# A change to a kernel

A Trainium2 kernel in Tile for eight cores. Each change is traced through the code before it is run; then its result is given, and at the end why.

## The reference

~~~python
import numpy as np
import jax
import jax.numpy as jnp
def _softmax(x, axis=-1):
    return jax.nn.softmax(x, axis=axis)
def _gelu(x):
    return jax.nn.gelu(x, approximate=True)
def _silu(x):
    return jax.nn.silu(x)
def _sigmoid(x):
    return jax.nn.sigmoid(x)
def _layernorm(x, axis=-1, eps=1e-05):
    m = jnp.mean(x, axis=axis, keepdims=True)
    v = jnp.var(x, axis=axis, keepdims=True)
    return (x - m) / jnp.sqrt(v + eps)
def _scatter_add(tgt, idx, src, axis=0):
    return tgt.at[idx].add(src)
def _segment_sum(src, seg, n):
    return jax.ops.segment_sum(src, seg, n)
kernel_name = 'mk_adj_preln_d2_adj_r2_fa68f9'
def setup_float32(seed: int=0):
    np.random.seed(seed)
    _w = jnp.asarray
    def _rec_inputs():
        import jax
        import jax.numpy as jnp
        _gk = jax.random.key(0)
        x = 7.34e-05 + 1 * jax.random.normal(jax.random.fold_in(_gk, 1), (16, 512, 256), jnp.float32)
        _a = jax.random.bernoulli(jax.random.fold_in(_gk, 2), 0.03125, (512, 512))
        _a = jnp.logical_or(_a, jnp.swapaxes(_a, -1, -2))
        _a = jnp.logical_or(_a, jnp.eye(512, dtype=bool))
        _af = _a.astype(jnp.float32)
        adj = _af
        return (x, adj)
    x, adj = _rec_inputs()
    def _L0_gnn_setup():
        import jax, jax.numpy as jnp
        import numpy as np
        B, N, D, H = (16, 1025, 256, 8)
        LN_EPS = 1e-05
        def _make_mask(key, n):
            n_proto = n - 1
            adj = jax.random.bernoulli(key, 0.03, (n_proto, n_proto)).astype(jnp.float32)
            adj = jnp.clip(adj + adj.T + jnp.eye(n_proto, dtype=jnp.float32), 0.0, 1.0)
            mask = jnp.zeros((n, n), dtype=jnp.float32)
            mask = mask.at[0, :].set(1.0).at[:, 0].set(1.0)
            mask = mask.at[1:, 1:].set(adj)
            return mask
        key = jax.random.key(0)
        ks = jax.random.split(key, 7)
        s = 1.0 / np.sqrt(D)
        return {'x': jax.random.normal(ks[0], (B, N, D), dtype=jnp.float32), 'w_qkv': jax.random.uniform(ks[1], (D, 3 * D), dtype=jnp.float32, minval=-s, maxval=s), 'w_proj': jax.random.uniform(ks[2], (D, D), dtype=jnp.float32, minval=-s, maxval=s), 'b_proj': jnp.zeros((D,), dtype=jnp.float32), 'ln_gamma': jnp.ones((D,), dtype=jnp.float32), 'ln_beta': jnp.zeros((D,), dtype=jnp.float32), 'attn_mask': _make_mask(ks[3], N)}
    _L0_gnn_all = _L0_gnn_setup()
    _L0_gnn_in = {k: v for k, v in _L0_gnn_all.items() if k in ('w_qkv', 'w_proj', 'b_proj', 'ln_gamma', 'ln_beta')}
    del _L0_gnn_all
    def _L1_gnn_setup():
        import jax, jax.numpy as jnp
        import numpy as np
        B, N, D, H = (4, 1024, 256, 8)
        HD = D // H
        key = jax.random.key(0)
        ks = jax.random.split(key, 10)
        x = jax.random.normal(ks[0], (B, N, D), dtype=jnp.float32)
        adj = (jax.random.uniform(ks[1], (N, N)) < 0.1).astype(jnp.float32)
        s = 1.0 / np.sqrt(D)
        Wq = jax.random.normal(ks[2], (D, D), dtype=jnp.float32) * s
        Wk = jax.random.normal(ks[3], (D, D), dtype=jnp.float32) * s
        Wv = jax.random.normal(ks[4], (D, D), dtype=jnp.float32) * s
        Wo = jax.random.normal(ks[5], (D, D), dtype=jnp.float32) * s
        bq = jnp.zeros((D,), jnp.float32)
        bk = jnp.zeros((D,), jnp.float32)
        bv = jnp.zeros((D,), jnp.float32)
        bo = jnp.zeros((D,), jnp.float32)
        return {'x': x, 'adj': adj, 'Wq': Wq, 'bq': bq, 'Wk': Wk, 'bk': bk, 'Wv': Wv, 'bv': bv, 'Wo': Wo, 'bo': bo}
    _L1_gnn_all = _L1_gnn_setup()
    _L1_gnn_in = {k: v for k, v in _L1_gnn_all.items() if k in ('Wq', 'bq', 'Wk', 'bk', 'Wv', 'bv', 'Wo', 'bo')}
    del _L1_gnn_all
    return {'x': x, 'adj': adj, 'L0_gnn_w_qkv': _L0_gnn_in['w_qkv'], 'L0_gnn_w_proj': _L0_gnn_in['w_proj'], 'L0_gnn_b_proj': _L0_gnn_in['b_proj'], 'L0_gnn_ln_gamma': _L0_gnn_in['ln_gamma'], 'L0_gnn_ln_beta': _L0_gnn_in['ln_beta'], 'L1_gnn_Wq': _L1_gnn_in['Wq'], 'L1_gnn_bq': _L1_gnn_in['bq'], 'L1_gnn_Wk': _L1_gnn_in['Wk'], 'L1_gnn_bk': _L1_gnn_in['bk'], 'L1_gnn_Wv': _L1_gnn_in['Wv'], 'L1_gnn_bv': _L1_gnn_in['bv'], 'L1_gnn_Wo': _L1_gnn_in['Wo'], 'L1_gnn_bo': _L1_gnn_in['bo']}
def reference_float32(x, adj, L0_gnn_w_qkv, L0_gnn_w_proj, L0_gnn_b_proj, L0_gnn_ln_gamma, L0_gnn_ln_beta, L1_gnn_Wq, L1_gnn_bq, L1_gnn_Wk, L1_gnn_bk, L1_gnn_Wv, L1_gnn_bv, L1_gnn_Wo, L1_gnn_bo):
    import jax
    import jax.numpy as jnp
    def _L0_gnn_ref(x, w_qkv, w_proj, b_proj, ln_gamma, ln_beta, attn_mask):
        import jax, jax.numpy as jnp
        import numpy as np
        B, N, D, H = (16, 1025, 256, 8)
        LN_EPS = 1e-05
        def _make_mask(key, n):
            n_proto = n - 1
            adj = jax.random.bernoulli(key, 0.03, (n_proto, n_proto)).astype(jnp.float32)
            adj = jnp.clip(adj + adj.T + jnp.eye(n_proto, dtype=jnp.float32), 0.0, 1.0)
            mask = jnp.zeros((n, n), dtype=jnp.float32)
            mask = mask.at[0, :].set(1.0).at[:, 0].set(1.0)
            mask = mask.at[1:, 1:].set(adj)
            return mask
        b, n, d = x.shape
        hd = d // H
        scale = hd ** (-0.5)
        qkv = (x @ w_qkv).reshape(b, n, 3, H, hd).transpose(2, 0, 3, 1, 4)
        q, k, v = (qkv[0], qkv[1], qkv[2])
        attn = jnp.einsum('bhnd,bhmd->bhnm', q, k) * scale
        attn = jnp.where(attn_mask[None, None] == 0, -jnp.inf, attn)
        attn = jax.nn.softmax(attn, axis=-1)
        o = jnp.einsum('bhnm,bhmd->bhnd', attn, v).transpose(0, 2, 1, 3).reshape(b, n, d)
        o = o @ w_proj + b_proj
        mu = jnp.mean(o, axis=-1, keepdims=True)
        var = jnp.mean(jnp.square(o - mu), axis=-1, keepdims=True)
        ln = (o - mu) * jax.lax.rsqrt(var + LN_EPS) * ln_gamma + ln_beta
        return o + ln
    def _L1_gnn_ref(x, adj, Wq, bq, Wk, bk, Wv, bv, Wo, bo):
        import jax, jax.numpy as jnp
        import numpy as np
        B, N, D, H = (4, 1024, 256, 8)
        HD = D // H
        b, n, d = x.shape
        q = (x @ Wq + bq).reshape(b, n, H, HD)
        k = (x @ Wk + bk).reshape(b, n, H, HD)
        v = (x @ Wv + bv).reshape(b, n, H, HD)
        scores = jnp.einsum('bqhd,bkhd->bhqk', q, k) / jnp.sqrt(jnp.float32(HD))
        scores = scores + (1.0 - adj)[None, None, :, :] * -1000000000.0
        attn = jax.nn.softmax(scores, axis=-1)
        out = jnp.einsum('bhqk,bkhd->bqhd', attn, v).reshape(b, n, d)
        return out @ Wo + bo
    h = jnp.maximum(_layernorm(x, axis=-1), 0.0)
    x = x + _L0_gnn_ref(h, L0_gnn_w_qkv, L0_gnn_w_proj, L0_gnn_b_proj, L0_gnn_ln_gamma, L0_gnn_ln_beta, adj)
    h = jnp.maximum(_layernorm(x, axis=-1), 0.0)
    x = x + _L1_gnn_ref(h, adj, L1_gnn_Wq, L1_gnn_bq, L1_gnn_Wk, L1_gnn_bk, L1_gnn_Wv, L1_gnn_bv, L1_gnn_Wo, L1_gnn_bo)
    return x
_drawn_inputs = setup_float32
def setup_float32(seed=0):
    import zlib
    import numpy as np
    out = dict(_drawn_inputs(seed))
    spreads = {'L0_gnn_b_proj': (0.0, 0.1),
     'L0_gnn_ln_gamma': (1.0, 0.2),
     'L0_gnn_ln_beta': (0.0, 0.1),
     'L1_gnn_bq': (0.0, 0.8),
     'L1_gnn_bk': (0.0, 0.8),
     'L1_gnn_bv': (0.0, 0.1),
     'L1_gnn_bo': (0.0, 0.1)}
    factors = {'L1_gnn_Wq': 4.149, 'L1_gnn_Wk': 3.932}
    for name, (base, spread) in spreads.items():
        noise = np.random.default_rng([zlib.crc32(name.encode()), seed]).standard_normal(out[name].shape)
        drawn = base * np.exp(spread * noise) if base else spread * noise
        out[name] = jnp.asarray(drawn.astype(out[name].dtype))
    for name, factor in factors.items():
        out[name] = (out[name] * factor).astype(out[name].dtype)
    return out
def setup_inputs():
    return {k: jnp.asarray(v).astype(jnp.bfloat16) for k, v in setup_float32(0).items()}
def reference(**inputs):
    out = reference_float32(**{k: v.astype(jnp.float32) for k, v in inputs.items()})
    return jax.tree.map(lambda v: v.astype(jnp.bfloat16), out)
~~~

## The kernel

This version passes the check below.

~~~python
import concourse.bass as bass
import concourse.tile as tile
from concourse import mybir
F32 = mybir.dt.float32
BF16 = mybir.dt.bfloat16
ALU = mybir.AluOpType
AF = mybir.ActivationFunctionType
SCALE = 32.0 ** -0.5
EPS = 1e-5
NEG = -1.0e9
def input_shard_spec():
    return {"x": (("core_a", "core_b", "hbm"), None, None)}
def mask_on_pe(l, b, hf, g, kp):
    return kp == 1 and g == 0
def kernel(tc, ins, outs):
    nc = tc.nc
    out = outs[0]
    with (
        tc.sbuf_pool(name="const", bufs=1) as cp,
        tc.sbuf_pool(name="work", bufs=2) as wp,
        tc.psum_pool(name="ps_s", bufs=2) as ps_s,
        tc.psum_pool(name="ps_o", bufs=2) as ps_o,
        tc.psum_pool(name="ps_m", bufs=2) as ps_m,
    ):
        xs = [cp.tile([128, 4, 256], BF16, name=f"x{b}") for b in range(2)]
        xv = [ins["x"][b].rearrange("(p t) d -> p t d", t=4) for b in range(2)]
        wqkv = cp.tile([128, 2, 768], BF16, name="wqkv")
        adj = cp.tile([128, 4, 512], BF16, name="adj")
        nc.sync.dma_start(out=xs[0][:, 0:2, :], in_=xv[0][:, 0:2, :])
        nc.scalar.dma_start(out=xs[0][:, 2:4, :], in_=xv[0][:, 2:4, :])
        nc.sync.dma_start(out=wqkv[:], in_=ins["L0_gnn_w_qkv"][:].rearrange("(c p) n -> p c n", p=128))
        nc.scalar.dma_start(out=adj[:], in_=ins["adj"][:].rearrange("(p t) d -> p t d", t=4))
        nc.sync.dma_start(out=xs[1][:], in_=xv[1])
        W = {}
        for n in ("L0_gnn_w_proj", "L1_gnn_Wq", "L1_gnn_Wk", "L1_gnn_Wv", "L1_gnn_Wo"):
            W[n] = cp.tile([128, 2, 256], BF16, name="w" + n)
        bc = {}
        for n in ("L0_gnn_b_proj", "L0_gnn_ln_gamma", "L0_gnn_ln_beta", "L1_gnn_bv", "L1_gnn_bo"):
            bc[n] = cp.tile([128, 256], BF16, name="b" + n)
        bcol, braw = {}, {}
        for n in ("L1_gnn_bq", "L1_gnn_bk"):
            braw[n] = cp.tile([128, 2], BF16, name="r" + n)
            bcol[n] = cp.tile([128, 2], F32, name="c" + n)
        def ldw(n):
            nc.sync.dma_start(out=W[n][:], in_=ins[n][:].rearrange("(c p) n -> p c n", p=128))
        def ldb(n):
            nc.sync.dma_start(out=bc[n][:], in_=ins[n][:].unsqueeze(0).broadcast_to([128, 256]))
        ldb("L0_gnn_ln_beta")
        ldw("L0_gnn_w_proj")
        ldb("L0_gnn_b_proj")
        ldb("L0_gnn_ln_gamma")
        for n in ("L1_gnn_Wq", "L1_gnn_Wk", "L1_gnn_Wv"):
            ldw(n)
        for n in ("L1_gnn_bq", "L1_gnn_bk"):
            nc.sync.dma_start(out=braw[n][:], in_=ins[n][:].rearrange("(c p) -> p c", p=128))
        ldb("L1_gnn_bv")
        ldw("L1_gnn_Wo")
        ldb("L1_gnn_bo")
        ident = cp.tile([128, 128], BF16, name="ident")
        nc.gpsimd.memset(ident[:], 0.0)
        nc.gpsimd.affine_select(out=ident[:], in_=ident[:], compare_op=ALU.not_equal, fill=1.0,
                                base=0, pattern=[[-1, 128]], channel_multiplier=1)
        mhalf = cp.tile([128, 4], F32, name="mhalf")
        nc.gpsimd.memset(mhalf[:], -0.5)
        vaug = {}
        for l in range(2):
            for b in range(2):
                vaug[l, b] = cp.tile([128, 4, 8, 33], BF16, name=f"vaug{l}{b}")
                nc.gpsimd.memset(vaug[l, b][:, :, :, 32:33], 1.0)
        for n in ("L1_gnn_bq", "L1_gnn_bk"):
            nc.gpsimd.tensor_copy(bcol[n][:], braw[n][:])
        maskT = cp.tile([128, 4, 512], BF16, name="maskT")
        maskB = cp.tile([128, 4, 512], BF16, name="maskB")
        def masks():
            for kt in range(4):
                mp = ps_m.tile([128, 4, 128], BF16, name="mp", tag="m")
                for t in range(4):
                    nc.tensor.transpose(mp[:, t, :], adj[:, t, :].rearrange("p (a k) -> p a k", k=4)[:, :, kt], ident[:])
                nc.vector.tensor_copy(maskT[:, kt, :], mp[:].rearrange("p t a -> p (t a)"))
                nc.gpsimd.tensor_scalar(maskB[:, kt, :], maskT[:, kt, :], -NEG, NEG, ALU.mult, ALU.add)
        def rstd_of(mv, tag, on_pool=True):
            n = 2
            ve = wp.tile([128, n], F32, name="ve" + tag, tag="ve")
            rstd = wp.tile([128, n], F32, name="rstd" + tag, tag="rstd", bufs=3)
            nc.gpsimd.tensor_scalar(ve[:], mv[:, :, 1], 1.0, EPS, ALU.mult, ALU.add)
            nc.gpsimd.tensor_tensor(rstd[:], ve[:], mhalf[:, 0:n], ALU.pow)
            nmr = wp.tile([128, n], F32, name="nmr" + tag, tag="nmr", bufs=3)
            nc.vector.scalar_tensor_tensor(nmr[:], mv[:, :, 0], -1.0, rstd[:], ALU.mult, ALU.mult)
            return rstd, nmr
        def stats(src, tag):
            mv = wp.tile([128, 2, 2], F32, name="mv" + tag, tag="mv", bufs=3)
            for t in range(2):
                st = wp.tile([128, 6], F32, name="st", tag="st", bufs=4)
                nc.vector.bn_stats(st[:], src[:, t, :])
                nc.vector.bn_aggr(mv[:, t, :], st[:])
            return mv
        class Pro:
            pass
        def pro_half(l, b, X, hf, pr):
            if hf == 0:
                pr.hT = wp.tile([128, 2, 512], BF16, name=f"hT{l}{b}", tag="hT")
            tag = f"{l}{b}{hf}"
            mv = stats(X, tag)
            rstd, nmr = rstd_of(mv, tag)
            h = wp.tile([128, 2, 256], BF16, name="h" + tag, tag="h", bufs=3)
            eng = nc.vector if (l == 0 and b == 0) else nc.gpsimd
            for t in range(2):
                eng.tensor_scalar(h[:, t, :], X[:, t, :], rstd[:, t:t + 1], nmr[:, t:t + 1], ALU.mult, ALU.add)
            hp = ps_m.tile([128, 2, 256], BF16, name="hp", tag="m")
            for t in range(2):
                for c in range(2):
                    nc.tensor.transpose(hp[:, c, t * 128:(t + 1) * 128], h[:, t, c * 128:(c + 1) * 128], ident[:])
            nc.vector.tensor_scalar(pr.hT[:, :, hf * 256:(hf + 1) * 256], hp[:], 0.0, None, ALU.max)
        def pro_v(l, b, hf, pr):
            va = vaug[l, b]
            vp = ps_m.tile([128, 2, 256], F32, name="vp", tag="m")
            for j in range(2):
                t = hf * 2 + j
                for c in range(2):
                    w = wqkv[:, c, 512:768] if l == 0 else W["L1_gnn_Wv"][:, c, :]
                    nc.tensor.matmul(vp[:, j, :], pr.hT[:, c, t * 128:(t + 1) * 128], w, start=(c == 0), stop=(c == 1))
            dst = va[:, 2 * hf:2 * hf + 2, :, 0:32]
            src = vp[:].rearrange("p t (h d) -> p t h d", d=32)
            if l == 0:
                nc.vector.tensor_copy(dst, src)
            else:
                bv = bc["L1_gnn_bv"][:].rearrange("p (h d) -> p h d", d=32).unsqueeze(1).broadcast_to([128, 2, 8, 32])
                nc.vector.tensor_tensor(dst, src, bv, ALU.add)
        def pro_qk(l, b, pr):
            pr.qT = wp.tile([128, 2, 512], BF16, name=f"qT{l}{b}", tag="qT")
            pr.kT = wp.tile([128, 2, 512], BF16, name=f"kT{l}{b}", tag="kT")
            for g in range(2):
                for dst, nm, off in ((pr.qT, "q", 0), (pr.kT, "k", 256)):
                    pp = ps_m.tile([128, 512], F32, name="pp", tag="m")
                    for c in range(2):
                        if l == 0:
                            w = wqkv[:, c, off + g * 128: off + (g + 1) * 128]
                        else:
                            w = W["L1_gnn_W" + nm][:, c, g * 128:(g + 1) * 128]
                        nc.tensor.matmul(pp[:], w, pr.hT[:, c, :], start=(c == 0), stop=(c == 1))
                    if l == 0:
                        if nm == "q":
                            nc.scalar.copy(dst[:, g, :], pp[:])
                        else:
                            nc.vector.tensor_copy(dst[:, g, :], pp[:])
                    else:
                        bia = bcol["L1_gnn_b" + nm][:, g:g + 1]
                        if nm == "q":
                            nc.scalar.activation(dst[:, g, :], pp[:], AF.Identity, bias=bia)
                        else:
                            nc.vector.tensor_scalar(dst[:, g, :], pp[:], bia, None, ALU.add)
        def attn_half(l, b, hf, pr):
            va = vaug[l, b]
            oT = wp.tile([128, 2, 256], BF16, name=f"oT{l}{b}{hf}", tag="oT")
            q0 = hf * 256
            for g in range(2):
                O = ps_o.tile([128, 2, 256], F32, name="O", tag="O")
                for kp in range(2):
                    pe_mask = mask_on_pe(l, b, hf, g, kp)
                    P = wp.tile([128, 4, 2, 256], BF16, name="P", tag="P", bufs=6)
                    mk = maskT[:, 2 * kp:2 * kp + 2, q0:q0 + 256]
                    for hp in range(2):
                        S = ps_s.tile([128, 2, 2, 256], F32, name="S", tag="S")
                        if pe_mask:
                            for j in range(2):
                                nc.tensor.matmul(S[:, j, :, :], ident[:], maskB[:, 2 * kp:2 * kp + 2, q0:q0 + 256],
                                                 start=True, stop=False, skip_group_check=True)
                        for k2 in range(2):
                            kt = kp * 2 + k2
                            for j in range(2):
                                h = hp * 2 + j
                                nc.tensor.matmul(S[:, j, k2, :], pr.kT[32 * h:32 * h + 32, g, kt * 128:(kt + 1) * 128],
                                                 pr.qT[32 * h:32 * h + 32, g, q0:q0 + 256],
                                                 start=(not pe_mask and k2 == 0), stop=True, skip_group_check=True)
                        nc.scalar.activation(P[:, 2 * hp:2 * hp + 2, :, :], S[:], AF.Exp, scale=SCALE)
                    if not pe_mask:
                        nc.vector.tensor_tensor(P[:, 0:3], P[:, 0:3], mk.unsqueeze(1).broadcast_to([128, 3, 2, 256]), ALU.mult)
                        nc.gpsimd.tensor_tensor(P[:, 3], P[:, 3], mk, ALU.mult)
                    for k2 in range(2):
                        kt = kp * 2 + k2
                        for h in range(4):
                            for j in range(2):
                                nc.tensor.matmul(O[:, j, h * 33:(h + 1) * 33], P[:, h, k2, j * 128:(j + 1) * 128],
                                                 va[:, kt, 4 * g + h, :],
                                                 start=(kp == 0 and k2 == 0 and j == 0 and h == 0),
                                                 stop=(kp == 1 and k2 == 1), skip_group_check=True)
                rz = wp.tile([128, 2, 4], F32, name="rz", tag="rz")
                Ov = O[:, :, 0:132].rearrange("p q (h d) -> p q h d", d=33)
                nc.vector.reciprocal(rz[:], Ov[:, :, :, 32])
                osb = wp.tile([128, 2, 128], BF16, name="osb", tag="osb")
                nc.vector.tensor_tensor(osb[:].rearrange("p q (h d) -> p q h d", d=32), Ov[:, :, :, 0:32],
                                        rz[:].unsqueeze(3).broadcast_to([128, 2, 4, 32]), ALU.mult)
                op = ps_m.tile([128, 256], BF16, name="op", tag="m")
                for j in range(2):
                    nc.tensor.transpose(op[:, j * 128:(j + 1) * 128], osb[:, j, :], ident[:])
                nc.vector.tensor_copy(oT[:, g, :], op[:])
            return oT
        def project(oT, w):
            pr = ps_m.tile([128, 2, 256], F32, name="pr", tag="m")
            for j in range(2):
                for c in range(2):
                    nc.tensor.matmul(pr[:, j, :], oT[:, c, j * 128:(j + 1) * 128], w[:, c, :], start=(c == 0), stop=(c == 1))
            return pr
        def b2(t):
            return t[:].unsqueeze(1).broadcast_to([128, 2, 256])
        xb, x1, x1b = {}, {}, {}
        def epi0(b, hf, oT):
            t0 = 2 * hf
            pr = project(oT, W["L0_gnn_w_proj"])
            o = wp.tile([128, 2, 256], F32, name=f"o{b}{hf}", tag="o")
            nc.vector.tensor_tensor(o[:], pr[:], b2(bc["L0_gnn_b_proj"]), ALU.add)
            mv = stats(o, f"e{b}{hf}")
            rstd, nmr = rstd_of(mv, f"e{b}{hf}")
            z = wp.tile([128, 2, 256], BF16, name=f"z{b}{hf}", tag="z")
            xo = wp.tile([128, 2, 256], F32, name=f"xo{b}{hf}", tag="xo")
            X1 = cp.tile([128, 2, 256], F32, name=f"x1_{b}{hf}")
            nc.gpsimd.tensor_tensor(xo[:], o[:], xb[b][:, t0:t0 + 2, :], ALU.add)
            for t in range(2):
                nc.gpsimd.tensor_scalar(z[:, t, :], o[:, t, :], rstd[:, t:t + 1], nmr[:, t:t + 1], ALU.mult, ALU.add)
            nc.vector.tensor_tensor(z[:], z[:], b2(bc["L0_gnn_ln_gamma"]), ALU.mult)
            nc.vector.tensor_tensor(X1[:], z[:], xo[:], ALU.add)
            return X1
        every = {(b, hf): cp.tile([128, 8, 512], BF16, name=f"every{b}{hf}") for b in range(2) for hf in range(2)}
        outv = out[:].rearrange("(r b) (p t) d -> b p r (t d)", b=2, t=4)
        def epi1(b, hf, oT):
            pr = project(oT, W["L1_gnn_Wo"])
            fin = wp.tile([128, 2, 256], BF16, name=f"fin{b}{hf}", tag="fin")
            nc.vector.tensor_tensor(fin[:], pr[:], x1b[b, hf][:], ALU.add)
            ev = every[b, hf]
            with tc.collective(replica_groups=[list(range(8))], shared_outs=[ev[:]], sems=1) as cc:
                (recv,) = cc.sems
                inc = cc.remote_dma_broadcast_einops(ev[:], fin[:].rearrange("p t d -> p (t d)"), remote_sem=recv, repeat="R p f -> S p R f")
                cc.wait_inc(recv, inc, acquire=[ev[:]])
            nc.sync.dma_start(out=outv[b][:, :, hf * 512:(hf + 1) * 512], in_=ev[:])
        def make_xb(b):
            xb[b] = cp.tile([128, 4, 256], F32, name=f"xb{b}")
            nc.gpsimd.tensor_tensor(xb[b][:], xs[b][:], bc["L0_gnn_ln_beta"][:].unsqueeze(1).broadcast_to([128, 4, 256]), ALU.add)
        def make_x1b(b, hf):
            x1b[b, hf] = cp.tile([128, 2, 256], F32, name=f"x1b{b}{hf}")
            nc.gpsimd.tensor_tensor(x1b[b, hf][:], x1[b, hf][:], b2(bc["L1_gnn_bo"]), ALU.add)
        pros = {(l, b): Pro() for l in range(2) for b in range(2)}
        def pro0(b):
            for hf in range(2):
                pro_half(0, b, xs[b][:, 2 * hf:2 * hf + 2, :], hf, pros[0, b])
            pro_qk(0, b, pros[0, b])
            for hf in range(2):
                pro_v(0, b, hf, pros[0, b])
        def layer0(b):
            for hf in range(2):
                oT = attn_half(0, b, hf, pros[0, b])
                x1[b, hf] = epi0(b, hf, oT)
                pro_half(1, b, x1[b, hf], hf, pros[1, b])
                pro_v(1, b, hf, pros[1, b])
            pro_qk(1, b, pros[1, b])
        pro0(0)
        masks()
        make_xb(0)
        make_xb(1)
        pro0(1)
        layer0(0)
        layer0(1)
        for b in range(2):
            for hf in range(2):
                make_x1b(b, hf)
        for b in range(2):
            for hf in range(2):
                oT = attn_half(1, b, hf, pros[1, b])
                epi1(b, hf, oT)
~~~

## The check

Each version is built for the chip and then run in the instruction-level simulator with its race detector on. The run must end, and the outputs must be finite and agree with the reference within bounds. A version can fail by a data race, a semaphore race, a deadlock, NaN or inf, wrong values, a read of memory that it has not written, or a refusal by the build. The simulator fills memory that was never written with NaN and refuses most reads of bytes that still belong to an earlier tile. Tile gives a tile its slot at its first write; tiles of one tag take their slots in the order in which the code first writes them, while other ready work may be reordered; a deadlock over slots is found when the kernel is built. The race detector takes semaphore waits and drains, with what follows from them, as order. Queue order serves between TensorE's matmuls and transposes, except in the row-tile case below; on another engine it does not order a compute instruction's write after an earlier compute instruction's read, whatever the distance. It also counts as data races, when nothing orders them, two engines on one PSUM bank and 32-partition quadrant, reads included; two matmuls from different row tiles of one tiling mode into one bank and quadrant; and two Pool instructions in which different Q7 cores both read or both write the same 16 partitions, the cores being counted from each operand's start partition. A wait on an engine's compute instruction covers its earlier compute instructions. Most reads of SBUF or PSUM bytes last written under another tensor's name are refused, padding included.

## Change 1, to the kernel above

~~~diff
--- before.py
+++ after.py
@@ -3,15 +3,30 @@
 from concourse import mybir
 F32 = mybir.dt.float32
 BF16 = mybir.dt.bfloat16
+NEG = -1.0e9
 ALU = mybir.AluOpType
 AF = mybir.ActivationFunctionType
 SCALE = 32.0 ** -0.5
 EPS = 1e-5
-NEG = -1.0e9
+LAG = 3
 def input_shard_spec():
     return {"x": (("core_a", "core_b", "hbm"), None, None)}
-def mask_on_pe(l, b, hf, g, kp):
-    return kp == 1 and g == 0
+def unit_list():
+    us = []
+    for l in range(2):
+        for b in range(2):
+            for hf in range(2):
+                if (l, b, hf) == (0, 0, 0):
+                    us += [(l, b, hf, g, kp, hp) for kp in range(2) for g in range(2) for hp in range(2)]
+                else:
+                    us += [(l, b, hf, g, kp, hp) for g in range(2) for kp in range(2) for hp in range(2)]
+    return us
+def mask_engine(l, b, hf, i):
+    if l == 0:
+        return "VGVEGVVG"[i]
+    if (b, hf) == (1, 1):
+        return "VGVVGVVV"[i]
+    return "VGVVGVVG"[i]
 def kernel(tc, ins, outs):
     nc = tc.nc
     out = outs[0]
@@ -21,6 +36,7 @@
         tc.psum_pool(name="ps_s", bufs=2) as ps_s,
         tc.psum_pool(name="ps_o", bufs=2) as ps_o,
         tc.psum_pool(name="ps_m", bufs=2) as ps_m,
+        tc.manual_schedule(engines={mybir.EngineType.PE}),
     ):
         xs = [cp.tile([128, 4, 256], BF16, name=f"x{b}") for b in range(2)]
         xv = [ins["x"][b].rearrange("(p t) d -> p t d", t=4) for b in range(2)]
@@ -35,10 +51,10 @@
         for n in ("L0_gnn_w_proj", "L1_gnn_Wq", "L1_gnn_Wk", "L1_gnn_Wv", "L1_gnn_Wo"):
             W[n] = cp.tile([128, 2, 256], BF16, name="w" + n)
         bc = {}
-        for n in ("L0_gnn_b_proj", "L0_gnn_ln_gamma", "L0_gnn_ln_beta", "L1_gnn_bv", "L1_gnn_bo"):
+        for n in ("L0_gnn_b_proj", "L0_gnn_ln_gamma", "L0_gnn_ln_beta", "L1_gnn_bo"):
             bc[n] = cp.tile([128, 256], BF16, name="b" + n)
         bcol, braw = {}, {}
-        for n in ("L1_gnn_bq", "L1_gnn_bk"):
+        for n in ("L1_gnn_bq", "L1_gnn_bk", "L1_gnn_bv"):
             braw[n] = cp.tile([128, 2], BF16, name="r" + n)
             bcol[n] = cp.tile([128, 2], F32, name="c" + n)
         def ldw(n):
@@ -49,220 +65,314 @@
         ldw("L0_gnn_w_proj")
         ldb("L0_gnn_b_proj")
         ldb("L0_gnn_ln_gamma")
-        for n in ("L1_gnn_Wq", "L1_gnn_Wk", "L1_gnn_Wv"):
+        for n in ("L1_gnn_Wv", "L1_gnn_Wk", "L1_gnn_Wq"):
             ldw(n)
-        for n in ("L1_gnn_bq", "L1_gnn_bk"):
+        for n in ("L1_gnn_bq", "L1_gnn_bk", "L1_gnn_bv"):
             nc.sync.dma_start(out=braw[n][:], in_=ins[n][:].rearrange("(c p) -> p c", p=128))
-        ldb("L1_gnn_bv")
         ldw("L1_gnn_Wo")
         ldb("L1_gnn_bo")
         ident = cp.tile([128, 128], BF16, name="ident")
         nc.gpsimd.memset(ident[:], 0.0)
         nc.gpsimd.affine_select(out=ident[:], in_=ident[:], compare_op=ALU.not_equal, fill=1.0,
                                 base=0, pattern=[[-1, 128]], channel_multiplier=1)
-        mhalf = cp.tile([128, 4], F32, name="mhalf")
-        nc.gpsimd.memset(mhalf[:], -0.5)
+        epsc = cp.tile([128, 1], F32, name="epsc")
+        nc.gpsimd.memset(epsc[:], EPS)
+        inv = cp.tile([128, 128], BF16, name="inv")
+        nc.gpsimd.memset(inv[:], 1.0 / 128.0)
         vaug = {}
         for l in range(2):
             for b in range(2):
                 vaug[l, b] = cp.tile([128, 4, 8, 33], BF16, name=f"vaug{l}{b}")
                 nc.gpsimd.memset(vaug[l, b][:, :, :, 32:33], 1.0)
-        for n in ("L1_gnn_bq", "L1_gnn_bk"):
-            nc.gpsimd.tensor_copy(bcol[n][:], braw[n][:])
         maskT = cp.tile([128, 4, 512], BF16, name="maskT")
         maskB = cp.tile([128, 4, 512], BF16, name="maskB")
-        def masks():
+        def masks(hf):
             for kt in range(4):
-                mp = ps_m.tile([128, 4, 128], BF16, name="mp", tag="m")
-                for t in range(4):
-                    nc.tensor.transpose(mp[:, t, :], adj[:, t, :].rearrange("p (a k) -> p a k", k=4)[:, :, kt], ident[:])
-                nc.vector.tensor_copy(maskT[:, kt, :], mp[:].rearrange("p t a -> p (t a)"))
-                nc.gpsimd.tensor_scalar(maskB[:, kt, :], maskT[:, kt, :], -NEG, NEG, ALU.mult, ALU.add)
-        def rstd_of(mv, tag, on_pool=True):
-            n = 2
-            ve = wp.tile([128, n], F32, name="ve" + tag, tag="ve")
-            rstd = wp.tile([128, n], F32, name="rstd" + tag, tag="rstd", bufs=3)
-            nc.gpsimd.tensor_scalar(ve[:], mv[:, :, 1], 1.0, EPS, ALU.mult, ALU.add)
-            nc.gpsimd.tensor_tensor(rstd[:], ve[:], mhalf[:, 0:n], ALU.pow)
-            nmr = wp.tile([128, n], F32, name="nmr" + tag, tag="nmr", bufs=3)
-            nc.vector.scalar_tensor_tensor(nmr[:], mv[:, :, 0], -1.0, rstd[:], ALU.mult, ALU.mult)
-            return rstd, nmr
-        def stats(src, tag):
-            mv = wp.tile([128, 2, 2], F32, name="mv" + tag, tag="mv", bufs=3)
+                mp = ps_m.tile([128, 2, 128], BF16, name="mp", tag="m")
+                for j in range(2):
+                    t = 2 * hf + j
+                    nc.tensor.transpose(mp[:, j, :], adj[:, t, :].rearrange("p (a k) -> p a k", k=4)[:, :, kt], ident[:])
+                nc.vector.tensor_scalar(maskT[:, kt, hf * 256:(hf + 1) * 256],
+                                        mp[:].rearrange("p t a -> p (t a)"), 0.0, None, ALU.not_equal)
+                nc.gpsimd.tensor_scalar(maskB[:, kt, hf * 256:(hf + 1) * 256], maskT[:, kt, hf * 256:(hf + 1) * 256],
+                                        -NEG, NEG, ALU.mult, ALU.add)
+                if kt % 2 == 1:
+                    yield 0
+        def ln_stats(src, tag):
+            mv = wp.tile([128, 2, 2], F32, name="mv" + tag, tag="mv", bufs=4)
             for t in range(2):
                 st = wp.tile([128, 6], F32, name="st", tag="st", bufs=4)
                 nc.vector.bn_stats(st[:], src[:, t, :])
                 nc.vector.bn_aggr(mv[:, t, :], st[:])
-            return mv
+            rstd = wp.tile([128, 2], F32, name="rstd" + tag, tag="rstd", bufs=4)
+            nc.scalar.activation(rstd[:], mv[:, :, 1], AF.Ln, bias=epsc[:])
+            nc.scalar.activation(rstd[:], rstd[:], AF.Exp, scale=-0.5)
+            return mv, rstd
         class Pro:
             pass
-        def pro_half(l, b, X, hf, pr):
-            if hf == 0:
-                pr.hT = wp.tile([128, 2, 512], BF16, name=f"hT{l}{b}", tag="hT")
-            tag = f"{l}{b}{hf}"
-            mv = stats(X, tag)
-            rstd, nmr = rstd_of(mv, tag)
-            h = wp.tile([128, 2, 256], BF16, name="h" + tag, tag="h", bufs=3)
+        pros = {(l, b): Pro() for l in range(2) for b in range(2)}
+        for l in range(2):
+            for b in range(2):
+                pr = pros[l, b]
+                pr.done = set()
+                pr.hT = cp.tile([128, 2, 512], BF16, name=f"hT{l}{b}")
+                pr.qk = cp.tile([128, 2, 2, 512], BF16, name=f"qk{l}{b}")
+        def pro_h(l, b, hf, X):
+            pr = pros[l, b]
+            mv, rstd = ln_stats(X, f"{l}{b}{hf}")
+            h = wp.tile([128, 2, 256], BF16, name=f"h{l}{b}{hf}", tag="h", bufs=3)
             eng = nc.vector if (l == 0 and b == 0) else nc.gpsimd
             for t in range(2):
-                eng.tensor_scalar(h[:, t, :], X[:, t, :], rstd[:, t:t + 1], nmr[:, t:t + 1], ALU.mult, ALU.add)
+                eng.tensor_scalar(h[:, t, :], X[:, t, :], mv[:, t, 0:1], rstd[:, t:t + 1], ALU.subtract, ALU.mult)
+            pr.h = h
+        def pro_hT(l, b, hf):
+            pr = pros[l, b]
             hp = ps_m.tile([128, 2, 256], BF16, name="hp", tag="m")
             for t in range(2):
                 for c in range(2):
-                    nc.tensor.transpose(hp[:, c, t * 128:(t + 1) * 128], h[:, t, c * 128:(c + 1) * 128], ident[:])
+                    nc.tensor.transpose(hp[:, c, t * 128:(t + 1) * 128], pr.h[:, t, c * 128:(c + 1) * 128], ident[:])
             nc.vector.tensor_scalar(pr.hT[:, :, hf * 256:(hf + 1) * 256], hp[:], 0.0, None, ALU.max)
-        def pro_v(l, b, hf, pr):
-            va = vaug[l, b]
+        def pro_qk(l, b, hf, g):
+            pr = pros[l, b]
+            pr.done.add(("qk", hf, g))
+            pp = ps_m.tile([128, 2, 256], F32, name="pp", tag="m")
+            for i, nm in enumerate("qk"):
+                for c in range(2):
+                    if l == 0:
+                        w = wqkv[:, c, i * 256 + g * 128: i * 256 + (g + 1) * 128]
+                    else:
+                        w = W["L1_gnn_W" + nm][:, c, g * 128:(g + 1) * 128]
+                    nc.tensor.matmul(pp[:, i, :], w, pr.hT[:, c, hf * 256:(hf + 1) * 256], start=(c == 0), stop=(c == 1))
+            dst = pr.qk[:, :, g, hf * 256:(hf + 1) * 256]
+            if l == 0 and b == 0:
+                nc.scalar.copy(dst[:, 0], pp[:, 0, :])
+                nc.vector.tensor_copy(dst[:, 1], pp[:, 1, :])
+            elif l == 0:
+                nc.vector.tensor_copy(dst, pp[:])
+            else:
+                for i, nm in enumerate("qk"):
+                    nc.vector.tensor_scalar(dst[:, i], pp[:, i, :], bcol["L1_gnn_b" + nm][:, g:g + 1], None, ALU.add)
+        def pro_v(l, b, hf):
+            pr = pros[l, b]
+            pr.done.add(("v", hf))
             vp = ps_m.tile([128, 2, 256], F32, name="vp", tag="m")
             for j in range(2):
                 t = hf * 2 + j
                 for c in range(2):
                     w = wqkv[:, c, 512:768] if l == 0 else W["L1_gnn_Wv"][:, c, :]
                     nc.tensor.matmul(vp[:, j, :], pr.hT[:, c, t * 128:(t + 1) * 128], w, start=(c == 0), stop=(c == 1))
-            dst = va[:, 2 * hf:2 * hf + 2, :, 0:32]
+            dst = vaug[l, b][:, 2 * hf:2 * hf + 2, :, 0:32]
             src = vp[:].rearrange("p t (h d) -> p t h d", d=32)
             if l == 0:
                 nc.vector.tensor_copy(dst, src)
             else:
-                bv = bc["L1_gnn_bv"][:].rearrange("p (h d) -> p h d", d=32).unsqueeze(1).broadcast_to([128, 2, 8, 32])
-                nc.vector.tensor_tensor(dst, src, bv, ALU.add)
-        def pro_qk(l, b, pr):
-            pr.qT = wp.tile([128, 2, 512], BF16, name=f"qT{l}{b}", tag="qT")
-            pr.kT = wp.tile([128, 2, 512], BF16, name=f"kT{l}{b}", tag="kT")
+                nc.scalar.copy(dst, src)
+        def pro_rest(l, b, hf):
+            pro_hT(l, b, hf)
+            yield 1
             for g in range(2):
-                for dst, nm, off in ((pr.qT, "q", 0), (pr.kT, "k", 256)):
-                    pp = ps_m.tile([128, 512], F32, name="pp", tag="m")
-                    for c in range(2):
-                        if l == 0:
-                            w = wqkv[:, c, off + g * 128: off + (g + 1) * 128]
-                        else:
-                            w = W["L1_gnn_W" + nm][:, c, g * 128:(g + 1) * 128]
-                        nc.tensor.matmul(pp[:], w, pr.hT[:, c, :], start=(c == 0), stop=(c == 1))
-                    if l == 0:
-                        if nm == "q":
-                            nc.scalar.copy(dst[:, g, :], pp[:])
-                        else:
-                            nc.vector.tensor_copy(dst[:, g, :], pp[:])
-                    else:
-                        bia = bcol["L1_gnn_b" + nm][:, g:g + 1]
-                        if nm == "q":
-                            nc.scalar.activation(dst[:, g, :], pp[:], AF.Identity, bias=bia)
-                        else:
-                            nc.vector.tensor_scalar(dst[:, g, :], pp[:], bia, None, ALU.add)
-        def attn_half(l, b, hf, pr):
-            va = vaug[l, b]
-            oT = wp.tile([128, 2, 256], BF16, name=f"oT{l}{b}{hf}", tag="oT")
+                pro_qk(l, b, hf, g)
+                yield 0
+            pro_v(l, b, hf)
+            yield 0
+        def project(oT, w, brow):
+            pr = ps_m.tile([128, 2, 256], F32, name="pr", tag="m")
+            for j in range(2):
+                nc.tensor.matmul(pr[:, j, :], inv[:], brow, start=True, stop=False)
+                for c in range(2):
+                    nc.tensor.matmul(pr[:, j, :], oT[:, c, j * 128:(j + 1) * 128], w[:, c, :], start=False, stop=(c == 1))
+            return pr
+        def b2(t):
+            return t[:].unsqueeze(1).broadcast_to([128, 2, 256])
+        xb, x1 = {}, {}
+        crow = cp.tile([128, 256], BF16, name="crow")
+        bvb = cp.tile([128, 2, 128], BF16, name="bvb")
+        def make_crow():
+            for n in ("L1_gnn_bq", "L1_gnn_bk", "L1_gnn_bv"):
+                nc.gpsimd.tensor_copy(bcol[n][:], braw[n][:])
+            for c in range(2):
+                nc.gpsimd.tensor_scalar(bvb[:, c, :], inv[:], 128.0, bcol["L1_gnn_bv"][:, c:c + 1], ALU.mult, ALU.mult)
+            yield 2
+            pc = ps_m.tile([128, 256], F32, name="pc", tag="m")
+            for c in range(2):
+                nc.tensor.matmul(pc[:], bvb[:, c, :], W["L1_gnn_Wo"][:, c, :], start=(c == 0), stop=(c == 1))
+            nc.vector.tensor_tensor(crow[:], pc[:], bc["L1_gnn_bo"][:], ALU.add)
+            yield 0
+        def make_xb(b):
+            xb[b] = cp.tile([128, 4, 256], F32, name=f"xb{b}")
+            nc.gpsimd.tensor_tensor(xb[b][:], xs[b][:], bc["L0_gnn_ln_beta"][:].unsqueeze(1).broadcast_to([128, 4, 256]), ALU.add)
+        every = {(b, hf): cp.tile([128, 8, 512], BF16, name=f"every{b}{hf}") for b in range(2) for hf in range(2)}
+        outv = out[:].rearrange("(r b) (p t) d -> b p r (t d)", b=2, t=4)
+        def emit_scores(u, e):
+            l, b, hf, g, kp, hp = u
+            qk = pros[l, b].qk
             q0 = hf * 256
-            for g in range(2):
-                O = ps_o.tile([128, 2, 256], F32, name="O", tag="O")
-                for kp in range(2):
-                    pe_mask = mask_on_pe(l, b, hf, g, kp)
-                    P = wp.tile([128, 4, 2, 256], BF16, name="P", tag="P", bufs=6)
-                    mk = maskT[:, 2 * kp:2 * kp + 2, q0:q0 + 256]
-                    for hp in range(2):
-                        S = ps_s.tile([128, 2, 2, 256], F32, name="S", tag="S")
-                        if pe_mask:
-                            for j in range(2):
-                                nc.tensor.matmul(S[:, j, :, :], ident[:], maskB[:, 2 * kp:2 * kp + 2, q0:q0 + 256],
-                                                 start=True, stop=False, skip_group_check=True)
-                        for k2 in range(2):
-                            kt = kp * 2 + k2
-                            for j in range(2):
-                                h = hp * 2 + j
-                                nc.tensor.matmul(S[:, j, k2, :], pr.kT[32 * h:32 * h + 32, g, kt * 128:(kt + 1) * 128],
-                                                 pr.qT[32 * h:32 * h + 32, g, q0:q0 + 256],
-                                                 start=(not pe_mask and k2 == 0), stop=True, skip_group_check=True)
-                        nc.scalar.activation(P[:, 2 * hp:2 * hp + 2, :, :], S[:], AF.Exp, scale=SCALE)
-                    if not pe_mask:
-                        nc.vector.tensor_tensor(P[:, 0:3], P[:, 0:3], mk.unsqueeze(1).broadcast_to([128, 3, 2, 256]), ALU.mult)
-                        nc.gpsimd.tensor_tensor(P[:, 3], P[:, 3], mk, ALU.mult)
-                    for k2 in range(2):
-                        kt = kp * 2 + k2
-                        for h in range(4):
-                            for j in range(2):
-                                nc.tensor.matmul(O[:, j, h * 33:(h + 1) * 33], P[:, h, k2, j * 128:(j + 1) * 128],
-                                                 va[:, kt, 4 * g + h, :],
-                                                 start=(kp == 0 and k2 == 0 and j == 0 and h == 0),
-                                                 stop=(kp == 1 and k2 == 1), skip_group_check=True)
+            S = ps_s.tile([128, 2, 2, 256], F32, name="S", tag="S")
+            if e == "E":
+                for j in range(2):
+                    nc.tensor.matmul(S[:, j, :, :], ident[:], maskB[:, 2 * kp:2 * kp + 2, q0:q0 + 256],
+                                     start=True, stop=False, skip_group_check=True)
+            for k2 in range(2):
+                kt = kp * 2 + k2
+                for j in range(2):
+                    h = hp * 2 + j
+                    nc.tensor.matmul(S[:, j, k2, :], qk[32 * h:32 * h + 32, 1, g, kt * 128:(kt + 1) * 128],
+                                     qk[32 * h:32 * h + 32, 0, g, q0:q0 + 256],
+                                     start=(e != "E" and k2 == 0), stop=True, skip_group_check=True)
+            P = wp.tile([128, 2, 2, 256], BF16, name="P", tag="P", bufs=8)
+            nc.scalar.activation(P[:], S[:], AF.Exp, scale=SCALE)
+            return P
+        def emit_mask(u, P, e):
+            l, b, hf, g, kp, hp = u
+            mk = maskT[:, 2 * kp:2 * kp + 2, hf * 256:(hf + 1) * 256]
+            eng = nc.vector if e == "V" else nc.gpsimd
+            eng.tensor_tensor(P[:], P[:], mk.unsqueeze(1).broadcast_to([128, 2, 2, 256]), ALU.mult)
+        Ot, left, oTs = {}, {}, {}
+        def emit_pv(u, P):
+            l, b, hf, g, kp, hp = u
+            key = (l, b, hf, g)
+            first = key not in Ot
+            if first:
+                Ot[key] = ps_o.tile([128, 2, 256], F32, name="O", tag="O")
+                left[key] = 4
+            O = Ot[key]
+            left[key] -= 1
+            for k2 in range(2):
+                kt = kp * 2 + k2
+                for jh in range(2):
+                    h = hp * 2 + jh
+                    for j in range(2):
+                        nc.tensor.matmul(O[:, j, h * 33:(h + 1) * 33], P[:, jh, k2, j * 128:(j + 1) * 128],
+                                         vaug[l, b][:, kt, 4 * g + h, :],
+                                         start=(first and k2 == 0 and jh == 0 and j == 0),
+                                         stop=(left[key] == 0 and k2 == 1), skip_group_check=True)
+            if left[key] == 0:
                 rz = wp.tile([128, 2, 4], F32, name="rz", tag="rz")
                 Ov = O[:, :, 0:132].rearrange("p q (h d) -> p q h d", d=33)
                 nc.vector.reciprocal(rz[:], Ov[:, :, :, 32])
-                osb = wp.tile([128, 2, 128], BF16, name="osb", tag="osb")
+                osb = wp.tile([128, 2, 128], BF16, name="osb", tag="osb", bufs=3)
                 nc.vector.tensor_tensor(osb[:].rearrange("p q (h d) -> p q h d", d=32), Ov[:, :, :, 0:32],
                                         rz[:].unsqueeze(3).broadcast_to([128, 2, 4, 32]), ALU.mult)
-                op = ps_m.tile([128, 256], BF16, name="op", tag="m")
-                for j in range(2):
-                    nc.tensor.transpose(op[:, j * 128:(j + 1) * 128], osb[:, j, :], ident[:])
-                nc.vector.tensor_copy(oT[:, g, :], op[:])
-            return oT
-        def project(oT, w):
-            pr = ps_m.tile([128, 2, 256], F32, name="pr", tag="m")
+                return finish_g(key, osb)
+            return None
+        def finish_g(key, osb):
+            l, b, hf, g = key
+            yield 1
+            op = ps_m.tile([128, 256], BF16, name="op", tag="m")
             for j in range(2):
-                for c in range(2):
-                    nc.tensor.matmul(pr[:, j, :], oT[:, c, j * 128:(j + 1) * 128], w[:, c, :], start=(c == 0), stop=(c == 1))
-            return pr
-        def b2(t):
-            return t[:].unsqueeze(1).broadcast_to([128, 2, 256])
-        xb, x1, x1b = {}, {}, {}
+                nc.tensor.transpose(op[:, j * 128:(j + 1) * 128], osb[:, j, :], ident[:])
+            if (l, b, hf) not in oTs:
+                oTs[l, b, hf] = wp.tile([128, 2, 256], BF16, name=f"oT{l}{b}{hf}", tag="oT")
+                fin = False
+            else:
+                fin = True
+            oT = oTs[l, b, hf]
+            nc.vector.tensor_copy(oT[:, g, :], op[:])
+            yield 1
+            if fin:
+                if l == 0:
+                    yield from epi0(b, hf, oT)
+                else:
+                    yield from epi1(b, hf, oT)
         def epi0(b, hf, oT):
             t0 = 2 * hf
-            pr = project(oT, W["L0_gnn_w_proj"])
-            o = wp.tile([128, 2, 256], F32, name=f"o{b}{hf}", tag="o")
-            nc.vector.tensor_tensor(o[:], pr[:], b2(bc["L0_gnn_b_proj"]), ALU.add)
-            mv = stats(o, f"e{b}{hf}")
-            rstd, nmr = rstd_of(mv, f"e{b}{hf}")
+            pr = project(oT, W["L0_gnn_w_proj"], bc["L0_gnn_b_proj"][:])
+            mv, rstd = ln_stats(pr, f"e{b}{hf}")
+            xo = wp.tile([128, 2, 256], F32, name=f"xo{b}{hf}", tag="xo")
+            nc.vector.tensor_tensor(xo[:], pr[:], xb[b][:, t0:t0 + 2, :], ALU.add)
+            nmr = wp.tile([128, 2], F32, name="nmr", tag="nmr")
+            nc.vector.scalar_tensor_tensor(nmr[:], mv[:, :, 0], -1.0, rstd[:], ALU.mult, ALU.mult)
             z = wp.tile([128, 2, 256], BF16, name=f"z{b}{hf}", tag="z")
-            xo = wp.tile([128, 2, 256], F32, name=f"xo{b}{hf}", tag="xo")
+            for t in range(2):
+                nc.scalar.activation(z[:, t, :], pr[:, t, :], AF.Identity, bias=nmr[:, t:t + 1], scale=rstd[:, t:t + 1])
+            nc.vector.tensor_tensor(z[:], z[:], b2(bc["L0_gnn_ln_gamma"]), ALU.mult)
             X1 = cp.tile([128, 2, 256], F32, name=f"x1_{b}{hf}")
-            nc.gpsimd.tensor_tensor(xo[:], o[:], xb[b][:, t0:t0 + 2, :], ALU.add)
-            for t in range(2):
-                nc.gpsimd.tensor_scalar(z[:, t, :], o[:, t, :], rstd[:, t:t + 1], nmr[:, t:t + 1], ALU.mult, ALU.add)
-            nc.vector.tensor_tensor(z[:], z[:], b2(bc["L0_gnn_ln_gamma"]), ALU.mult)
-            nc.vector.tensor_tensor(X1[:], z[:], xo[:], ALU.add)
-            return X1
-        every = {(b, hf): cp.tile([128, 8, 512], BF16, name=f"every{b}{hf}") for b in range(2) for hf in range(2)}
-        outv = out[:].rearrange("(r b) (p t) d -> b p r (t d)", b=2, t=4)
+            nc.gpsimd.tensor_tensor(X1[:], z[:], xo[:], ALU.add)
+            x1[b, hf] = X1
+            pro_h(1, b, hf, X1)
+            add(pro_rest(1, b, hf), now[0] + 7, 32 + 16 * b)
+            yield 0
         def epi1(b, hf, oT):
-            pr = project(oT, W["L1_gnn_Wo"])
+            pr = project(oT, W["L1_gnn_Wo"], crow[:])
             fin = wp.tile([128, 2, 256], BF16, name=f"fin{b}{hf}", tag="fin")
-            nc.vector.tensor_tensor(fin[:], pr[:], x1b[b, hf][:], ALU.add)
+            nc.vector.tensor_tensor(fin[:], pr[:], x1[b, hf][:], ALU.add)
             ev = every[b, hf]
             with tc.collective(replica_groups=[list(range(8))], shared_outs=[ev[:]], sems=1) as cc:
                 (recv,) = cc.sems
                 inc = cc.remote_dma_broadcast_einops(ev[:], fin[:].rearrange("p t d -> p (t d)"), remote_sem=recv, repeat="R p f -> S p R f")
                 cc.wait_inc(recv, inc, acquire=[ev[:]])
             nc.sync.dma_start(out=outv[b][:, :, hf * 512:(hf + 1) * 512], in_=ev[:])
-        def make_xb(b):
-            xb[b] = cp.tile([128, 4, 256], F32, name=f"xb{b}")
-            nc.gpsimd.tensor_tensor(xb[b][:], xs[b][:], bc["L0_gnn_ln_beta"][:].unsqueeze(1).broadcast_to([128, 4, 256]), ALU.add)
-        def make_x1b(b, hf):
-            x1b[b, hf] = cp.tile([128, 2, 256], F32, name=f"x1b{b}{hf}")
-            nc.gpsimd.tensor_tensor(x1b[b, hf][:], x1[b, hf][:], b2(bc["L1_gnn_bo"]), ALU.add)
-        pros = {(l, b): Pro() for l in range(2) for b in range(2)}
-        def pro0(b):
+            yield 0
+        active = []
+        now = [0]
+        def add(gen, at, deadline):
+            active.append([at, gen, deadline])
+        def run_fillers(slot, n):
+            while n > 0:
+                ready = [e for e in active if e[0] <= slot]
+                if not ready:
+                    return
+                e = min(ready, key=lambda e: e[2])
+                try:
+                    e[0] = slot + next(e[1])
+                except StopIteration:
+                    active.remove(e)
+                    continue
+                n -= 1
+        def force(done, what, slot):
+            while what not in done:
+                e = min(active, key=lambda e: e[2])
+                print("forced", what, "at", slot)
+                try:
+                    e[0] = slot + next(e[1])
+                except StopIteration:
+                    active.remove(e)
+        def pro0b1():
             for hf in range(2):
-                pro_half(0, b, xs[b][:, 2 * hf:2 * hf + 2, :], hf, pros[0, b])
-            pro_qk(0, b, pros[0, b])
-            for hf in range(2):
-                pro_v(0, b, hf, pros[0, b])
-        def layer0(b):
-            for hf in range(2):
-                oT = attn_half(0, b, hf, pros[0, b])
-                x1[b, hf] = epi0(b, hf, oT)
-                pro_half(1, b, x1[b, hf], hf, pros[1, b])
-                pro_v(1, b, hf, pros[1, b])
-            pro_qk(1, b, pros[1, b])
-        pro0(0)
-        masks()
-        make_xb(0)
-        make_xb(1)
-        pro0(1)
-        layer0(0)
-        layer0(1)
+                pro_h(0, 1, hf, xs[1][:, 2 * hf:2 * hf + 2, :])
+                yield 3
+                yield from pro_rest(0, 1, hf)
+        def seq(*gens):
+            for g in gens:
+                yield from g
+        def one(f, *a):
+            f(*a)
+            yield 0
+        for hf in range(2):
+            pro_h(0, 0, hf, xs[0][:, 2 * hf:2 * hf + 2, :])
+            pro_hT(0, 0, hf)
+            if hf == 0:
+                pro_qk(0, 0, 0, 0)
+                pro_qk(0, 0, 0, 1)
         for b in range(2):
-            for hf in range(2):
-                make_x1b(b, hf)
-        for b in range(2):
-            for hf in range(2):
-                oT = attn_half(1, b, hf, pros[1, b])
-                epi1(b, hf, oT)
+            make_xb(b)
+        add(seq(masks(0), one(pro_v, 0, 0, 0), one(pro_qk, 0, 0, 1, 0), one(pro_qk, 0, 0, 1, 1),
+                one(pro_v, 0, 0, 1), masks(1), make_crow()), 0, 0)
+        add(pro0b1(), 6, 16)
+        units = unit_list()
+        Ps = {}
+        for s in range(len(units) + LAG):
+            now[0] = s
+            if s < len(units):
+                u = units[s]
+                pr = pros[u[0], u[1]]
+                for hf in {u[2], u[4]}:
+                    force(pr.done, ("qk", hf, u[3]), s)
+                e = mask_engine(u[0], u[1], u[2], s % 8)
+                Ps[s] = emit_scores(u, e)
+            if s == 0:
+                run_fillers(s, 3)
+            if s >= LAG:
+                u2 = units[s - LAG]
+                force(pros[u2[0], u2[1]].done, ("v", u2[4]), s)
+                gen = emit_pv(units[s - LAG], Ps.pop(s - LAG))
+                if gen is not None:
+                    d = next(gen)
+                    add(gen, s + d, -1)
+            run_fillers(s, 1 if s >= 4 else 2)
+            if s < len(units) and e != "E":
+                emit_mask(u, Ps[s], e)
+        s = len(units) + LAG
+        while active:
+            s += 1
+            run_fillers(s, 8)
~~~

### Trace

1. Hunks in order.
 - `unit_list`, `mask_engine` and `LAG = 3` cut attention into 64 units `(l, b, hf, g, kp, hp)`.
 - `tc.manual_schedule` fixes the PE order as written.
 - `L1_gnn_bv` moves from a broadcast row to a column; new tiles are `epsc`, `inv`, `bvb`, `crow`.
 - `masks(hf)` becomes a generator, now with `not_equal`.
 - `ln_stats` computes rstd by Ln then Exp on ACT.
 - `hT` and `qk` become const tiles; the prologue splits into `pro_h` (sets `pr.h`) and the generator `pro_rest` (its `pro_hT` reads `pr.h`).
 - `project` gains a bias matmul.
 - `emit_scores`, `emit_mask`, `emit_pv`, `finish_g` use tags S, P (bufs 8), O, osb (bufs 3), oT.
 - `epi0` queues `pro_rest` through `add`; `run_fillers` and `force` decide the emission order.

2. PSUM banks. S is 4 KiB, two banks, times 2 bufs gives 4. O takes 2 banks and tag m takes 2. The total is 8, as before. The new `pp` tile [128, 2, 256] F32 is exactly one bank.

3. Is the bias matmul correct? `inv` is 1/128, exact in bf16, and `brow` is the same on all 128 partitions, so the product is the bias row. It has `start=True`, and the two weight matmuls add. The j=1 start clears the bits of the bank, but the j=0 sum is complete by then, and the Trainium skill's PSUM page says that only bits are cleared, not data. This closes.

4. `crow`: `bvb[k, c, m]` = inv·128·bv[c·128+k], so `pc` is bv @ Wo, and bo is added. Softmax rows sum to 1, so moving bv past attention is right. Its writers (`make_crow`) come at slots 2 and 4, long before `epi1`.

5. LayerNorm: exp(-0.5·ln(var+eps)) is rstd, and `(x - mean) * rstd` uses two F32 pointer scalars of one dtype. `epsc` is set by memset. Finite and right.

6. Two engines on one PSUM tile: `nc.scalar.copy(dst[:, 0], pp[:, 0, :])` beside the vector copy of `pp[:, 1, :]`, and in `epi0` ACT and DVE both read `pr`. These are accesses within one tensor, and same-bank accesses of two engines within a tensor are serialised by the framework. Score matmuls put head j in bank j, so one row tile meets each bank; the E-unit mask matmul uses the whole array, another mode.

7. Masks before use. At s=0, `run_fillers(0, 3)` emits both steps of `masks(0)` and `pro_v(0,0,0)`; then `run_fillers(0, 2)` emits both `pro_qk(0,0,1,·)`. `emit_mask` for unit 0 follows. Unit 3 is E with kp=0, hf=0; `maskB` for it was written at s=0. At s=1, `pro_v(0,0,1)` and half of `masks(1)`; at s=2 the rest. Hf=1 begins at s=8. Covered.

8. Slots: P[s] is read at s+3 while P[s+8] is written at s+8. In (0,0,0), O for g0 opens at s=3 and ends at s=8, g1 opens at s=5 and ends at s=10; the next O opens at s=11. Every reader is written before the write that reuses its slot, so no slot cycle appears.

9. Is `pr.h` still the right half when `pro_hT` runs? `pros[l, b]` is one object for both hf, and `pro_h` does `pr.h = h`. `pro_hT(l, b, hf)` looks up `pr.h` only when the generator step runs. For layer 0 b=0 the calls are adjacent, and `pro0b1` finishes `pro_rest` of hf=0 before `pro_h` of hf=1. Layer 1 depends on the filler timing, so it is run by hand.

10. (0,0,0): the last g1 unit is 7, with PV at s=10, and `d = next(gen)` gives 1, so the generator is ready at 11 with deadline -1. At s=11 it emits the transposes and yields 1. At s=12 it resumes into `epi0(0,0)`: `pro_h(1,0,0)` sets `pros[1,0].h` to h100, and `add(pro_rest(1,0,0), now[0] + 7, 32)` makes it ready at 19.

11. (0,0,1): units 8 to 15, last unit 15, PV at s=18, generator ready at 19 with deadline -1. At s=18 `pro_rest(1,0,0)` is not ready. The `force` at s=18 for `("qk", 1, 0)` of (0,1) takes the least deadline, which is `pro0b1` at 16, not 32. At s=19 both are ready, `run_fillers(19, 1)` permits one step, and `min` by deadline takes the finish generator (-1). At s=20 that generator is again least, and enters `epi0(0,1)`, whose `pro_h(1,0,1)` sets `pros[1,0].h` to h101.

12. Could `pro_rest(1,0,0)` have begun before that? At s=19 `force` seeks `("v", 0)` of (0,1), which `pro0b1` emitted by about s=16; at s=20 it seeks `("qk", 0, 1)`, emitted about s=14. Neither loop runs its body. So the first step of `pro_rest(1,0,0)` falls at s=21, after the overwrite. `pro_hT(1,0,0)` then transposes h101 into `hT[:, :, 0:256]`. Later `pro_rest(1,0,1)` transposes h101 again into columns 256 to 511.

13. Batch 1 repeats it: `epi0(1,0)` at s=28 gives ready 35; unit 31's PV is at s=34, its finish generator takes slot 35, and `epi0(1,1)` at s=36 overwrites `pros[1,1].h`.

14. Consequence: h100 is written and never read. No stall follows, since its slot has no outstanding reader, and h101 is properly ordered by dependencies. Layer 1's q, k and v for the first half of the tokens are copies of those of the second half. All numbers remain finite, yet every query attends over wrong keys and values, and the first half also has wrong queries. With the Wq and Wk factors near 4 the softmax is peaked, so the error is large against bounds for bf16.

15. Remaining: the collective and output DMA are as before, in the same order of (b, hf); each `fin` adds `x1[b, hf]` to `pr`, with bo inside `crow`. The new SBUF growth is far from the limit.

16. Weighing: the overwritten `pr.h` is fixed at trace time, so it is certain on every schedule. Nothing found earlier gives a race, a refusal or a hang. The forecast is a run that ends with finite but wrong outputs.

Verdict before the run: it gives wrong values (chance of passing: 5 in 100).

### Result

The version gave wrong values.

~~~text
AssertionError: relative error 2.218582e-01 > 2e-2
assert 0.22185820582716648 < 0.02
~~~

## Trying a fix

Steps 9 to 14 found it: at step 11 `pr.h = h` overwrites h100 before `pro_hT(1,0,0)` reads it. The relative error 2.218582e-01 against 2e-2 is that finite damage. Each half must keep its own tile, so `pr.h` becomes a dictionary keyed by `hf`.

~~~diff
--- before.py
+++ after.py
@@ -116,4 +116,5 @@
                 pr = pros[l, b]
                 pr.done = set()
+                pr.h = {}
                 pr.hT = cp.tile([128, 2, 512], BF16, name=f"hT{l}{b}")
                 pr.qk = cp.tile([128, 2, 2, 512], BF16, name=f"qk{l}{b}")
@@ -125,5 +126,5 @@
             for t in range(2):
                 eng.tensor_scalar(h[:, t, :], X[:, t, :], mv[:, t, 0:1], rstd[:, t:t + 1], ALU.subtract, ALU.mult)
-            pr.h = h
+            pr.h[hf] = h
         def pro_hT(l, b, hf):
             pr = pros[l, b]
@@ -131,5 +132,5 @@
             for t in range(2):
                 for c in range(2):
-                    nc.tensor.transpose(hp[:, c, t * 128:(t + 1) * 128], pr.h[:, t, c * 128:(c + 1) * 128], ident[:])
+                    nc.tensor.transpose(hp[:, c, t * 128:(t + 1) * 128], pr.h[hf][:, t, c * 128:(c + 1) * 128], ident[:])
             nc.vector.tensor_scalar(pr.hT[:, :, hf * 256:(hf + 1) * 256], hp[:], 0.0, None, ALU.max)
         def pro_qk(l, b, hf, g):
~~~

Each transpose now names its own half, whatever the filler timing. The new risk is tag h with 3 slots: h100 lives until s=21, and the tile that reuses its slot, h111, is first written at s=36, so no cycle forms. No space is added. The bias, mask and LayerNorm arithmetic hold when recounted; a smaller numerical error hidden under the large one is the remaining doubt. Chance of passing: 92 in 100.

The patched version passed the check.

The pass confirms that naming the half removes the wrong values, and that tag h holds with 3 slots. It does not test a chip, on which the patched version was not run. The patch cures the fault: it changes only which tile the transposes name, adds no order and gives up no part of the change. No other reader of `pr.h` is printed. The next tiles of tag h after h100 are h011 at s=17, h101 at s=20 and h110 at s=28. The transposes of h100 are traced at s=21, before s=28, so the conclusion that no cycle forms stands. The doubt about a hidden smaller error did not materialise within the check's bounds.

## Why change 1 failed

The rule is in the code: a Python name is resolved when the instruction is traced. A generator therefore reads `pr.h` at its resume, not at its `add`, and `pros[l, b]` is one object for both halves. Before the change `h` was a local name in `pro_half`, transposed in the same call, so no other half could rebind it. The wrong operand is built into the program, so a chip would read the same wrong tile (not run).

The trace in hindsight. The forecast was right, and by the real cause. Steps 9 to 13 decided it, chiefly step 11, which compared deadlines -1, 16 and 32.

The recount agrees with them: `pro_rest(1,0,0)` first runs at 21, after the forced `pro_v(0,1,1)`. The force at s=18 advances `pro0b1`, as step 11 says.

Step 15's "far from the limit" for SBUF was not added up. The failing run got as far as comparing values, so it settles space and slots; the patched version, which differs only in how `pr.h` is kept, also passed the race detector. Step 14's peaked softmax was an estimate of size; the message gives only the total error. The trace named no second fault, and the pass showed none.

To carry over. When straight-line code becomes generators run later by a scheduler, check every attribute read at resume time: step the ready slots and deadlines by hand and see whether the next producer rebinds the name before the delayed reader is traced.
